# A change to a kernel

A Trainium2 kernel in raw Bass. Each change is traced through the code before it is run; then its result is given, and at the end why.

## The inputs

From the reference program:

~~~python
kernel_name = 'mk_decoder_postln_d1_seqx_r4_331bc4'
~~~

The reference program's inputs, by name, type and shape:

~~~text
x: float32 [16, 112, 1024]
ctx_4096: float32 [16, 375, 1024]
L0_attn_Wqkv: float32 [1024, 768]
L0_attn_bqkv: float32 [768]
L0_attn_Wo: float32 [256, 1024]
L0_attn_bo: float32 [1024]
L0_xattn_Wq: float32 [1024, 1024]
L0_xattn_bq: float32 [1024]
L0_xattn_Wk: float32 [1024, 1024]
L0_xattn_bk: float32 [1024]
L0_ffn_gate_qweight: int32 [128, 2752]
L0_ffn_gate_scales: float32 [8, 2752]
L0_ffn_gate_qzeros: int32 [8, 344]
L0_ffn_gate_g_idx: int32 [1024]
L0_ffn_up_qweight: int32 [128, 2752]
L0_ffn_up_scales: float32 [8, 2752]
L0_ffn_up_qzeros: int32 [8, 344]
L0_ffn_up_g_idx: int32 [1024]
L0_ffn_down_qweight: int32 [344, 1024]
L0_ffn_down_scales: float32 [21, 1024]
L0_ffn_down_qzeros: int32 [21, 128]
L0_ffn_down_g_idx: int32 [2752]
~~~

## The kernel

This version passes the check below. Parts that the changes do not touch are left out, as marked.

~~~python
from contextlib import ExitStack
import numpy as np
import concourse.bass as bass
from concourse import mybir
F32 = mybir.dt.float32
F16 = mybir.dt.float16
BF16 = mybir.dt.bfloat16
I32 = mybir.dt.int32
U32 = mybir.dt.uint32
ALU = mybir.AluOpType
ACT = mybir.ActivationFunctionType
AX = mybir.AxisListType
RMAX = bass.bass_isa.ReduceOp.max
P = 128
EPS = 1e-5
PASSES = ((0, 0), (0, 1), (1, 0))
def decoder_layer(nc, t_in, out):
    x_d, ctx_d = t_in["x"], t_in["ctx_4096"]
    NB, S, D = x_d.shape
    CTX = ctx_d.shape[1]
# ... lines 21 to 24 left out
    KC = D // P
    HC = HD // P
    GB = 4
    NG = NB // GB
    TG = GB * S
    NT = NB * S
    NI = -(-FF // P)
    FP = NI * P
# ... lines 33 to 35 left out
    CP = [min(P, CTX - c * P) for c in range(-(-CTX // P))]
    CC = len(CP)
    XS = 1024.0
# ... lines 39 to 43 left out
    assert NG == 4 and NB % GB == 0 and TG <= 512 and D == 2 * HALF and NI % 2 == 0 and TT % 2 == 0 and KC == 8 and LASTC == P // 2
    assert 4 * GU == 32 and 3 * GD <= 64 and GD <= 32 and FF // 8 * GU == 64 * QZ and GU * FF % P == 0 and FF % 64 == 0
    x1_d = nc.dram_tensor("x1_scratch", (NT, D), F32).ap()
    x2_d = nc.dram_tensor("x2_scratch", (NT, D), F32).ap()
    x1p_d = nc.dram_tensor("x1_parts_scratch", (NT, 2 * D), F16).ap()
    wd_d = nc.dram_tensor("down_weights_scratch", (NI - 2, P, 2 * D), F16).ap()
    h_d = nc.dram_tensor("h_scratch", (TT, P, NI, 2, P), F16).ap()
# ... lines 51 to 54 left out
    with ExitStack() as ctx:
# ... lines 56 to 61 left out
        def carve(byte, shape, dt):
            size = {F32: 4, I32: 4, U32: 4, F16: 2, BF16: 2}[dt]
            n = int(np.prod(shape)) * size
            assert byte % 4 == 0 and n % 4 == 0 and byte + n <= ARENA, (byte, n)
            v = arena[:, byte // 4:(byte + n) // 4]
            if dt is not F32:
                v = v.bitcast(dt)
            if len(shape) == 2:
                v = v.rearrange("p (a b) -> p a b", b=shape[1])
            elif len(shape) == 3:
                v = v.rearrange("p (a b c) -> p a b c", b=shape[1], c=shape[2])
            elif len(shape) == 4:
                v = v.rearrange("p (a b c d) -> p a b c d", b=shape[1], c=shape[2], d=shape[3])
            return v
        at_x2t = 0
        at_tab = at_x2t + KC * NT * 4
        at_rest = at_tab + 4 * 2 * D + 2 * FP + 2 * 2 * D
        at_xs = at_rest
        at_xt = at_xs + 2 * D * 4
        at_yo = at_xt + KC * TG * 4
        at_gt = at_yo + 2 * D * 4
        at_m = at_gt + KC * TG * 4
        at_ctx = at_m + KC * D * 4
        at_ctxt = at_ctx + 3 * CC * D * 4
        CTXP = CC * P
        at_pt3 = at_ctxt + KC * CTXP * 4
        at_ub = at_pt3 + CC * S * 4
        x2t = carve(at_x2t, [2, KC, NT], F16)
        wk = carve(at_x2t, [KC, D], F32)
        wq = [carve(at_x2t + KC * D * 4 + i * KC * P * 4, [KC, P], F32) for i in range(2)]
        sel = [carve(at_tab + m * 4 * P, [2, P], BF16) for m in range(2)]
        tabc = [carve(at_tab + 8 * P + s * 8 * P, [2, 2 * P], BF16) for s in range(2)]
        selc = carve(at_tab + 24 * P, [P], BF16)
        tab_d = carve(at_tab + 28 * P, [D], BF16)
        xr3 = carve(at_tab + 28 * P + 2 * D, [2, D], F32)
        g_f = carve(at_tab + 28 * P + 10 * D, [2 * S], F32)
        x1p = carve(at_tab + 28 * P + 2 * D, [2, 2, D], F16)
        assert at_tab + 28 * P + 10 * D + 8 * S <= at_rest
        yo = carve(at_yo, [2, D], F32)
        xtp = carve(at_xt, [2, KC, TG], F16)
        gtp = carve(at_gt, [2, KC, TG], F16)
        acc_u = carve(at_ctxt, [D], F32)
        part = carve(at_ctxt + 4 * D, [D], F32)
        acc_v = carve(at_ub, [D], F32)
        qkt = carve(at_gt, [2 * HC, TG], F32)
        pr = carve(at_gt + 2 * HC * TG * 4, [GB, S], F32)
        pt = carve(at_gt + (2 * HC + 1) * TG * 4, [GB, S], F32)
        otp = carve(at_gt + (2 * HC + 2) * TG * 4, [2, HC, TG], F16)
        m32 = carve(at_m - 8 * D, [KC, D], F32)
        mp = carve(at_m, [KC, 2, D], F16)
        wqkv = carve(at_m - 2 * 3 * HD * 4, [KC, 3 * HD], F32)
        wqp = carve(at_m, [KC, 2, 3 * HD], F16)
        wo = carve(at_xs, [HC, D], F32)
        wop = carve(at_m + KC * 3 * HD * 4, [HC, 2, D], F16)
        xs = carve(at_ctx, [GB, D], F32)
        v_sb = carve(at_ctx + GB * D * 4, [GB, HD], F32)
# ... lines 118 to 128 stand in the diff
        at_tmp = at_ctx + (GB + 2) * D * 4 + HD * 4
        idx_b = carve(at_tmp, [2, D], BF16)
        idx_w = carve(at_tmp + 4 * D, [FF], BF16)
        assert at_tmp + 4 * D + 2 * FF <= at_ctxt
        at_low = at_x2t + (KC * D + 2 * KC * P) * 4
        flat = [t_in[f"L0_ffn_{m}_scales"].shape[0] * t_in[f"L0_ffn_{m}_scales"].shape[1] // P
                for m in ("gate", "up", "down")]
        NFL = sum(flat)
        at_fl = [sum(flat[:m]) for m in range(4)]
        s_all = carve(at_low, [NFL], F32)
        parts = carve(at_low + 4 * NFL, [3, NFL], BF16)
        NZ = [QZ, GD * D // 8 // P]
        qz = [carve(at_low + 10 * NFL + 4 * sum(NZ[:m]), [NZ[m]], U32) for m in range(2)]
        at_zi = at_low + 10 * NFL + 4 * sum(NZ)
        z_int = [carve(at_zi + 32 * sum(NZ[:m]), [8 * NZ[m]], U32) for m in range(2)]
        at_zb = at_zi + 32 * sum(NZ)
        z_bf = [carve(at_zb + 16 * sum(NZ[:m]), [8 * NZ[m]], BF16) for m in range(2)]
        at_ix = at_zb + 16 * sum(NZ)
        NX = (2 * KC, FF // 64)
        x_int = [carve(at_ix + 8 * sum(NX[:m]), [NX[m]], I32) for m in range(2)]
        x_neg = [carve(at_ix + 8 * sum(NX[:m]) + 4 * NX[m], [NX[m]], F32) for m in range(2)]
        at_xb = at_ix + 8 * sum(NX)
        x_bf = [carve(at_xb, [NX[0]], BF16), carve(at_xb + 2 * NX[0], [NX[1] + 1], BF16)]
        sel_w = carve(at_xb + 2 * sum(NX) + 2, [FP], BF16)
        assert at_xb + 2 * sum(NX) + 2 + 2 * FP <= at_tab
        SUMS = KC * NT * 4
        xsum = [carve(at_rest + i * SUMS // 2, [2, KC, NF], F16) for i in range(2)]
        at_f = at_rest + SUMS
        wgu = [None, None]
        wgu[0] = carve(at_f, [4 * OPS, 2, P], F16)
        at_f += OPS * 8 * P * 2
        wf32 = carve(at_f, [OPS * HALF], F32)
# ... lines 161 to 168 stand in the diff
        at_f += NT * 4
        wgu[1] = carve(at_f, [4 * OPS, 2, P], F16)
        at_spare = at_f + 8 * D
        at_f += OPS * 8 * P * 2
        wds = [carve(at_f + i * 4 * D, [2, D], F16) for i in range(2)]
        at_f += 8 * D
        h_f = carve(at_f, [TG], F32)
        g_a = [carve(at_f + (1 + i) * TG * 4, [TG], F32) for i in range(2)]
        g_b, g_c, g_d = [carve(at_f + (3 + i) * TG * 4, [TG], F32) for i in range(3)]
        g_act = g_a[0]
        up_c = wf32[:, D:D + TG]
        assert at_f + 6 * TG * 4 <= ARENA and at_f + 2 * TG * 4 <= ARENA - 4 * D
        at_pair = at_tab + 28 * P + 2 * D
        xab = [carve(at_pair + i * 4 * D, [D], F32) for i in range(2)]
        tsum = [wf32[:, 4 * HALF:4 * HALF + D], carve(ARENA - 4 * D, [D], F32)]
        xabp = [carve(at_spare, [2, D], F16), carve(at_pair + 8 * D, [2, D], F16)]
        assert at_pair + 12 * D <= at_rest
        NWT = 14
        wdt = [carve(at_rest + (1 - k) * SUMS // 2, [NWT // 2, 2, D], F16) for k in range(2)]
        wdb = carve(at_x2t + 16 * D, [NI - 2 - NWT, 2, D], F16)
        assert NWT * 4 * D <= SUMS and 16 * D + (NI - 2 - NWT) * 4 * D <= at_tab
# ... lines 190 to 195 left out
        ht = [carve(at, [NI, 2, P], F16) for at in (at_pair, at_rest + SUMS)]
        assert NI * 4 * P <= at_rest - at_pair and NI * 4 * P <= OPS * 8 * P * 2
# ... lines 198 to 220 left out
        cmx, cm1, pwc = col("cmx", CC + 1), col("cm1"), col("pwc")
        fc, il, ia = col("fc", GB), col("il", GB), col("ia", GB)
# ... lines 223 to 227 left out
        assert used[0] <= 192, used[0]
# ... lines 229 to 235 left out
        s_w0 = sem("wqkv_low_chunks_in"); s_w1 = sem("wqkv_high_chunks_in"); s_wo = sem("wo_in")
# ... lines 237 to 249 left out
        s_ch = sem("ctx_hi_ready"); s_cl = sem("ctx_lo_ready"); s_cm = sem("ctx_max_ready")
# ... lines 251 to 269 left out
        s_cx = [sem(f"ctx_chunk{c}_in") for c in range(CC)]
        s_ct = [sem(f"ctxT_slot{i}_in") for i in range(2)]; s_due = sem("ctxT_due")
        s_g = sem("g_in_psum"); s_ge = sem("g_copied"); s_re = sem("row_term_ready")
        s_l = sem("logits_in_psum"); s_le = sem("logits_copied"); s_rb = sem("row_term_with_biases")
        s_lm = sem("logit_max")
        s_ex3 = sem("exp3_done"); s_rc3 = sem("recip3_ready")
        s_pt3 = sem("p3T_in_psum"); s_ph = sem("p3T_hi_ready"); s_pl = sem("p3T_lo_ready")
        s_at = sem("attended_in_psum")
        s_y3 = sem("sum3_ready"); s_hi = sem("x2_hi_ready"); s_lo = sem("x2_lo_ready")
        s_x2t = sem("x2T_in"); s_x2f = sem("x2_f32_permuted")
        s_qw = [sem(f"qw_in{i}") for i in range(2)]; s_tc = [sem(f"tabc_in{i}") for i in range(2)]
        s_qd = sem("qw_down_in")
        s_ga = sem("gather_in_psum"); s_wf = sem("weights_f32_ready"); s_dq = sem("dequant_step")
        s_z = sem("no_low_part"); s_wh = sem("weights_hi_ready"); s_wl = sem("weights_lo_ready")
        s_uo = sem("last_up_copied"); s_gp = sem("gate_in_psum"); s_up = sem("up_in_psum")
        s_si = sem("silu_ready"); s_hf = sem("h_f32_ready"); s_hh = sem("h_hi_ready"); s_hl = sem("h_lo_ready")
        s_ho = [sem(f"h_out{i}") for i in range(2)]
        s_ht = [sem(f"hT_in{i}") for i in range(2)]; s_h0 = sem("hT_of_tile0_in")
        s_xf = [sem(f"x2_in{i}") for i in range(2)]
        s_d = sem("down_in_psum"); s_y5 = sem("sum5_ready"); s_n5 = sem("rows5_normalised")
        s_fin = [sem(f"final_out{i}") for i in range(2)]
        s_pr, PR0 = s_qk, 2 * HC * NG
        s_cp, CP0 = s_qke, 2 * HC * NG
        s_ad, AD0 = s_w, 2 * NB
        s_cmb, CM0 = s_oh, HC * NG
        s_tx, TX0 = s_xr[0], 8 * NB
        s_tb, TB0 = s_xb, NB
        s_th, TH0 = s_ol, HC * NG
        s_tl, TL0 = s_woh, HC
        s_tt, TT0 = s_xs[0:2], 16 * NG
        s_wds, WS0 = s_xs[2:4], 16 * NG
        s_wdl, WL0 = s_x1t[0:6], 32
        s_hlast, HL0 = s_x1t[6], 32
        block = ctx.enter_context(nc.Block())
        def rows(ap, n):
            return ap[bass.ds(n * S, S), :]
        x_rows = x_d.rearrange("b s d -> (b s) d")
        NLN = 2 * NB
        NGATHER = 3 * NI - 1
        def down_no(i):
            if isinstance(i, int) and i >= NI - 2:
                return NGATHER - NI + i
            return 3 * i + 4
        def is_last(i):
            return isinstance(i, int) and i == NI - 1
        def chunk_in(n, c):
            return (32 if c == CC - 1 else 16) * (n + 1)
        def known(n, limit):
            return isinstance(n, int) and n < limit
        def batches(g, has):
# ... lines 320 to 325 stand in the diff
            return psum[:, 0:2048] if known(q, 2) else psum[:, 2048:4096]
        def mixed_banks(s, b):
            return [bk[(2 * s + 3 * b + k) % 4][:, 0:TG] for k in range(4)]
        NPAIR = NB // 2
        def pair(i, k):
            return [2 * i + k] if i < NP and k < 2 else []
        MIXED_ORDER = (2, 0, 3, 1)
        def half_of(p, i):
            t = MIXED_ORDER[p] if mixed(i) else p
            return t, t // 2, p < 2 if mixed(i) else p % 2 == 0
        T = {}
        @block.vector
        def _(dve):
            for i in range(2):
                dve.sem_inc(s_yout[i], 16)
                dve.sem_inc(s_x1o[i], 16)
                dve.sem_inc(s_ho[i], 32)
                dve.sem_inc(s_fin[i], 16)
            dve.sem_inc(s_hf, 2)
            dve.sem_inc(s_hl, 1)
            dve.sem_inc(s_hh, 1)
            def norm_stats(y, k, summed, first):
# ... lines 348 to 352 left out
                dve.sem_inc(s_seen, 1)
# ... lines 354 to 370 left out
            def x_max(g):
                for b in range(GB):
                    dve.wait_ge(s_xs[b], 16 * g + 16)
                dve.tensor_reduce(xmx[0:S, :], xs[0:S, :, :].rearrange("p b d -> p (b d)"), AX.X, ALU.max,
                                  apply_absolute_value=True).then_inc(s_xm, 1)
            def x_factor(g):
                k = [0]
                def step(ins):
                    ins.then_inc(s_xf1, 1)
# ... lines 380 to 382 left out
                if known(g, 1):
                    w_step(dve.tensor_reduce(xmr, bk[4][:, 0:P], AX.X, ALU.max))
# ... lines 385 to 388 left out
            def group_factors(g):
                k = [0]
                def step(ins):
                    ins.then_inc(s_gf, 1)
# ... lines 393 to 399 left out
            def self_attention(g, more, beside=()):
# ... lines 401 to 409 left out
                dve.tensor_reduce(mx1[0:S, :], bk[2][0:S, 0:TG].rearrange("p (b k) -> p b k", b=GB), AX.X,
# ... lines 411 to 458 left out
            def step(ins):
                ins.then_inc(s_t, 1)
                steps[0] += 1
                dve.wait_ge(s_t, steps[0])
            def table_rows():
                dve.wait_ge(s_tin[0], 144)
                for m in range(3):
                    step(dve.tensor_reduce(amx[:, m:m + 1], s_all[:, at_fl[m]:at_fl[m + 1]], AX.X, ALU.max,
# ... lines 467 to 474 left out
            def row_numbers():
# ... lines 476 to 496 left out
                for j in range(8):
                    step(dve.memset(four[:, j:j + 1].bitcast(U32), 15 << (4 * j)))
            def table_parts():
# ... lines 500 to 525 left out
                for s in range(2):
                    step(dve.memset(tabc[s].rearrange("p a b -> p (a b)").bitcast(U32), 0))
                step(dve.memset(tab_d.bitcast(U32), 0))
# ... lines 529 to 539 left out
            def w_step(ins):
                ins.then_inc(s_wf1, 1)
# ... lines 542 to 548 left out
            def wo_split():
                dve.wait_ge(s_wo, 16)
                dve.tensor_reduce(wmx[:, 2:3], wo.rearrange("p c n -> p (c n)"), AX.X, ALU.max,
# ... lines 552 to 560 left out
            def w_max(h):
                dve.wait_ge((s_w0, s_w1)[h], 16)
                dve.tensor_reduce(wmx[:, h:h + 1], wqkv[:, h * KC // 2:(h + 1) * KC // 2, :].rearrange("p c f -> p (c f)"),
                                  AX.X, ALU.max, apply_absolute_value=True).then_inc(s_wm, 1)
            w_step(dve.memset(xmx, 0.0))
            w_step(dve.memset(xmb, 0.0))
            for b in range(GB):
                dve.wait_ge(s_xs[b], 16)
                w_step(dve.tensor_reduce(xmb[0:S, b:b + 1], xs[0:S, b, :], AX.X, ALU.max, apply_absolute_value=True))
            dve.tensor_reduce(xmx, xmb, AX.X, ALU.max).then_inc(s_xm, 1)
# ... lines 571 to 576 left out
            w_step(dve.tensor_reduce(wmr[:, 0:1], bk[5][:, 0:2 * P], AX.X, ALU.max))
# ... lines 578 to 589 left out
            w_step(dve.tensor_reduce(abv, vb_b, AX.X, ALU.max, apply_absolute_value=True))
# ... lines 591 to 593 left out
            self_attention(1, True, (table_rows,))
            self_attention(2, True)
            self_attention(NG - 1, False)
            def slot_fills(n, b):
                return 8 * (n - b % 2) + 16
            def row_term(n, b):
                dve.wait_ge(s_xr3[b % 2], slot_fills(n, b))
                dve.tensor_tensor_reduce(psum[0:S, 0:D], xr3[0:S, b % 2, :], u_b[0:S, :], 1.0, 0.0,
                                         ALU.mult, ALU.add, rr[0:S, b:b + 1]).then_inc(s_re, 1)
            def softmax_in(n, b):
                dve.wait_ge(s_re, n + 1)
                dve.tensor_scalar(rr[0:S, b:b + 1], rr[0:S, b:b + 1], c0[0:S, :], D ** -0.5, ALU.add,
                                  ALU.mult).then_inc(s_rb, 1)
                dve.wait_ge(s_l, n + 1)
                dve.wait_ge(s_rb, n + 1)
                dve.tensor_scalar(sp_[0:S, 0:CTX], bk[5][0:S, 0:CTX], il[0:S, b:b + 1], rr[0:S, b:b + 1],
# ... lines 610 to 618 stand in the diff
                    dve.wait_ge(s_cs, n + 1)
                    dve.tensor_reduce(cm1, cmx, AX.X, ALU.max).then_inc(s_cm, 1)
            def context_largest(n):
                dve.wait_ge(s_cr, n + 1)
                dve.tensor_reduce(pwc, rows_of_max[0 if known(n, 2) else 1], AX.X, ALU.max).then_inc(s_cf, 1)
            def context_factor(n, b, undo=True):
                k = [1]
                def step(ins):
                    ins.then_inc(s_cf, 1)
                    k[0] += 1
                    dve.wait_ge(s_cf, 4 * n + k[0])
                dve.wait_ge(s_cf, 4 * n + 1)
                step(dve.tensor_scalar(pwc.bitcast(I32), pwc.bitcast(I32), 0x7F800000, None, ALU.bitwise_and))
                if undo:
                    dve.tensor_scalar(il[:, b:b + 1], pwc, ig, None, ALU.mult)
                dve.tensor_scalar(ia[:, b:b + 1], pwc, 2.0 ** -14 / XS, None, ALU.mult)
                step(dve.reciprocal(fc[:, b:b + 1], pwc))
# ... lines 636 to 642 stand in the diff
                for c in range(CC):
                    ins = dve.scalar_tensor_tensor(pt3[0:CP[c], 1, c, :], bk[4][0:CP[c], c * P:c * P + S], XS,
                                                   pt3[0:CP[c], 0, c, :], ALU.mult, ALU.subtract)
                ins.then_inc(s_pl, 1)
            def masked(q, kind, s, e):
                if kind < 2:
                    w = wf32[:, kind * D:(kind + 1) * D]
                    dve.wait_ge(s_qw[s], 32 * (e + 1))
                    if not isinstance(q, int) or q >= 2:
                        dve.wait_ge(s_wh, q - 1)
                        dve.wait_ge(s_wl, q - 1)
                    words = qw_first if known(q, 2) else qw[s]
                    dve.tensor_tensor(w.bitcast(U32).rearrange("p (j n) -> p j n", j=8),
                                      words[kind].unsqueeze(1).to_broadcast([P, 8, P]),
                                      four.bitcast(U32).unsqueeze(2).to_broadcast([P, 8, P]),
                                      ALU.bitwise_and).then_inc(s_dq, 1)
                else:
                    w = wbuf_d
                    dve.wait_ge(s_qd, 16 * (NI + 1) if is_last(e) else 16 * (e + 1))
                    dve.tensor_scalar(w.bitcast(U32), w.bitcast(U32), nib.bitcast(U32), 15,
                                      ALU.logical_shift_right, ALU.bitwise_and).then_inc(s_dq, 1)
            def scaled(q, kind, done=None):
# ... lines 665 to 672 left out
                dve.tensor_tensor(w, w.bitcast(U32), zeros, ALU.subtract).then_inc(s_dq, 1)
# ... lines 674 to 714 left out
                    dve.scalar_tensor_tensor(y[:, cols], bk[6 + h][0:S, :], rc3[0:S, b:b + 1],
                                             xr3[0:S, b % 2, cols], ALU.mult, ALU.add).then_inc(s_y3, 1)
            def normalise(n, b, beside=None):
                y = yo[0:S, b % 2, :]
                norm_stats(y, NB + n, s_y3, 2 * n + 1)
                if beside is not None:
                    context_lo(beside, (b + 2) % GB, 0)
                norm_apply(y, NB + n, s_n)
            def cross_attention(g, more):
                for b, n, has in batches(g, more):
                    if not known(n, 1):
                        normalise(n - 1, (b + 3) % GB, n + 1 if has(1) else None)
                        if has(1):
                            context_lo(n + 1, (b + 1) % GB, 1)
                    softmax_in(n, b)
# ... lines 730 to 742 stand in the diff
                        hidden(0, 0)
                    add_attended(n, b)
                    if known(n, NB) and n == NB - 2:
                        dequant(1, 1, 0, 0)
                    if has(2):
                        context_largest(n + 2)
                        context_factor(n + 2, (b + 2) % GB)
            k = [0]
            def factor_step(ins):
                ins.then_inc(s_fs, 1)
                k[0] += 1
                dve.wait_ge(s_fs, k[0])
            def largest_of_m(lo, hi, to):
                dve.wait_ge(s_me, 2 + hi)
                factor_step(dve.tensor_reduce(mgp[:, to:to + 1], m32[:, lo:hi, :].rearrange("p a b -> p (a b)"), AX.X,
                                              ALU.max, apply_absolute_value=True))
            x1_lo(NB - 1, GB - 1)
            dve.memset(cxp[0][96:P, CC - 1, :, :], 0.0)
# ... lines 761 to 767 stand in the diff
            dve.memset(cxp[1][96:P, CC - 1, :, :], 0.0)
            context_largest(0)
            context_factor(0, 0, False)
            largest_of_m(0, 5, 0)
# ... lines 772 to 778 stand in the diff
            dve.tensor_reduce(mag[:, 0:1], mgp, AX.X, ALU.max).then_inc(s_mm, 1)
            dve.wait_ge(s_v2e, 1)
            dve.tensor_reduce(mag[:, 1:2], v2, AX.X, ALU.max, apply_absolute_value=True).then_inc(s_mm, 1)
            dve.wait_ge(s_mf, 1)
            factor_step(dve.tensor_scalar(magr[:, 0:1], magr[:, 0:1], LOW, None, ALU.max))
            factor_step(dve.scalar_tensor_tensor(magr[:, 1:2], magr[:, 0:1], 1024.0, magr[:, 1:2], ALU.mult, ALU.add))
            factor_step(dve.tensor_scalar(pwg.bitcast(I32), magr.bitcast(I32), 0x7F800000, None, ALU.bitwise_and))
            factor_step(dve.reciprocal(mag, pwg))
            factor_step(dve.tensor_scalar(fm, mag[:, 0:1], 2.0 ** 14, None, ALU.mult))
            FM = k[0]
            factor_step(dve.tensor_scalar(kg, pwg[:, 0:1], mag[:, 1:2], 1 / XS, ALU.mult, ALU.mult))
            factor_step(dve.tensor_scalar(v2s, v2, mag[:, 1:2], 2.0 ** 14, ALU.mult, ALU.mult))
            factor_step(dve.tensor_scalar(ig, pwg[:, 1:2], 2.0 ** -28 * D ** -0.5, None, ALU.mult))
            T["fm"], T["g"] = FM, k[0]
            dve.tensor_scalar(il[:, 0:1], ia[:, 0:1], ig, XS * 2.0 ** 14, ALU.mult, ALU.mult)
            for c in reversed(range(KC)):
# ... lines 795 to 800 left out
            for c in range(CC):
# ... lines 802 to 940 left out
        def _(pool):
            pool.memset(ident[:], 1.0).then_inc(s_cc, 1)
            pool.memset(mhalf, -0.5).then_inc(s_const, 1)
            pool.iota(rowid.bitcast(I32), pattern=[[0, 1]], base=0, channel_multiplier=1).then_inc(s_const, 1)
            pool.memset(ones[:], 1.0).then_inc(s_const, 1)
            pool.wait_ge(s_cc, 1)
            pool.affine_select(out=ident[:], in_=ident[:], compare_op=ALU.is_equal, fill=0.0, base=0,
# ... lines 948 to 951 left out
            def x_largest(g):
                pool.wait_ge(s_xm, g + 1)
                pool.sem_inc(s_seen2, 1)
# ... lines 955 to 988 left out
            def m_chunk(e, i):
# ... lines 990 to 993 left out
                for k, w in enumerate((D // 2, D // 4, D // 8)):
                    pool.wait_ge(s_uc, 4 * m + k + 1)
                    to = part[:, 0:w] if w > P else acc_u[:, bass.ds(m * P, P)]
                    pool.tensor_tensor(to, part[:, 0:w], part[:, w:2 * w], ALU.add).then_inc(s_uc, 1)
                pool.wait_ge(s_uc, 4 * m + 4)
                pool.tensor_tensor(part, wk[:, bass.ds(m, 1), :].rearrange("p o d -> p (o d)"),
                                   bqc[:, bass.ds(m, 1)].to_broadcast([P, D]), ALU.mult).then_inc(s_pu, 1)
# ... lines 1001 to 1003 left out
                pool.sem_inc(s_seen2, 1)
# ... lines 1005 to 1011 left out
            def x2_lo(n):
                pool.wait_ge(s_hi, n + 1)
                pool.tensor_tensor(x2p[0:S, 1, :], x2f[0:S, :], x2p[0:S, 0, :], ALU.subtract).then_inc(s_lo, 1)
# ... lines 1015 to 1018 left out
            def low_part(q, s, kind, sums=False):
                pool.wait_ge(s_wh, q + 1)
                if kind == 2:
                    ins = pool.tensor_tensor(wds[s][:, 1, :], wbuf_d, wds[s][:, 0, :], ALU.subtract)
                elif sums:
                    low_of_operands(s, 4, OPS)
                    ins = low_of_operands(s, 2, 4)
                else:
                    ins = low_of_operands(s, 2 * kind, 2 * kind + 2)
                ins.then_inc(s_wl, 1)
            def cross_attention(g, more):
                for b, n, has in batches(g, more):
                    if not known(n, 1):
                        inverse_std(NB + n - 1, S)
                    if has(2):
# ... lines 1034 to 1039 left out
                    if has(2):
# ... lines 1041 to 1104 left out
        def _(act):
            act.sem_inc(s_me, 2)
            def x_hi(g, places):
                for k in places:
                    act.wait_ge(s_xt, KC * g + k + 1)
                    act.activation(xtp[:, 0, KC - 1 - k, :], bk[xt_bank[k % 4]][:, 0:TG], ACT.Identity, scale=fx).then_inc(s_xh, 1)
            def x1_hi(n, b, filled):
                act.wait_ge(s_n, n + 1)
                act.wait_ge(s_x1o[b % 2], 16 * filled)
                act.activation(x1p[0:S, b % 2, 0, :], yo[0:S, b % 2, :], ACT.Identity, scale=XS).then_inc(s_x1h, 1)
            def self_attention(g, more):
                act.wait_ge(s_gf, 5 * g + 5)
                for f in range(2 * HC):
                    act.wait_ge(s_qk, 2 * HC * g + f + 1)
                    act.activation(qkt[:, f, :], bk[2 + f % 2][:, 0:TG], ACT.Identity, scale=kq,
# ... lines 1120 to 1122 left out
                if known(g, 1):
                    act.wait_ge(s_wf1, T["fwo"])
                    for c in range(HC):
                        act.activation(wop[:, c, 0, :], wo[:, c, :], ACT.Identity, scale=fww[:, 1:2]).then_inc(s_woh, 1)
# ... lines 1127 to 1133 left out
                for c in range(HC):
                    act.wait_ge(s_o, HC * g + c + 1)
                    act.activation(otp[:, 0, c, :], bk[3 - c][:, 0:TG], ACT.Identity, scale=fo).then_inc(s_oh, 1)
# ... lines 1137 to 1143 left out
            for k in range(KC):
# ... lines 1145 to 1147 left out
                act.activation(wqp[:, c, 0, :], wqkv[:, c, :], ACT.Identity, scale=fww[:, 0:1]).then_inc(s_wph, 1)
# ... lines 1149 to 1154 left out
            def m_chunk(e, i, more):
                act.wait_ge(s_m, 2 * e + i + 1)
                if more:
                    act.wait_ge(s_uc, 4 * (2 * e + i) + 1)
                    act.dma_start(wq[i], wq_v[:, :, bass.ds((2 * e + 2 + i) * P, P)]).then_inc(s_wq[i], 16)
                act.activation(m32[:, bass.ds(2 * e + i, 1), :].rearrange("p a b -> p (a b)"),
                               psum[:, i * 1024:(i + 1) * 1024], ACT.Identity).then_inc(s_me, 1)
            def g_out(k, y, q):
                act.wait_ge(s_g, k + 1)
                act.activation(gtp[:, 0, y, q * 2 * S:(q + 1) * 2 * S], bk[2 + y % 2][:, 0:2 * S], ACT.Identity,
                               scale=kg, bias=v2s[:, y:y + 1])
                if not known(k, 1):
                    act.wait_ge(s_gl, k)
                act.activation(g_f, bk[2 + y % 2][:, 0:2 * S], ACT.Identity, scale=kg,
                               bias=v2s[:, y:y + 1]).then_inc(s_ge, 1)
# ... lines 1170 to 1176 stand in the diff
                if not known(n, 1):
                    act.wait_ge(s_lo, n)
                act.activation(x2f[0:S, :].rearrange("p (c q) -> p c q", c=KC),
                               yo[0:S, b % 2, :].rearrange("p (q c) -> p c q", c=KC), ACT.Identity,
                               scale=XF).then_inc(s_x2f, 1)
                if not known(n, 1):
                    act.wait_ge(s_x2t, 16 * n)
                act.wait_ge(s_x2f, n + 1)
                act.activation(x2p[0:S, 0, :], x2f[0:S, :], ACT.Identity).then_inc(s_hi, 1)
            def probs_hi(n):
                act.wait_ge(s_pt3, n + 1)
                for c in range(CC):
                    ins = act.activation(pt3[0:CP[c], 0, c, :], bk[4][0:CP[c], c * P:c * P + S], ACT.Identity, scale=XS)
                ins.then_inc(s_ph, 1)
            def high_of_operands(s, lo, hi):
                return act.activation(wgu[s][:, lo * 4:hi * 4, 0, :],
                                      wf32[:, lo * HALF:hi * HALF].rearrange("p (c n) -> p c n", n=P), ACT.Identity)
            def high_part(q, s, kind, stored=None):
                act.wait_ge(s_wf, q + 1)
                if kind == 2:
                    if stored is not None:
                        act.wait_ge(s_wds[s], WS0 + 16 * stored)
                    act.activation(wds[s][:, 0, :], wbuf_d, ACT.Identity).then_inc(s_wh, 1)
                else:
                    high_of_operands(s, 2 * kind, 2 * kind + 2).then_inc(s_wh, 1)
            def hidden_hi(i, p):
# ... lines 1203 to 1207 left out
                act.activation(h_st[0:n, 0, t * TG:(t + 1) * TG], h_f[0:n, :], ACT.Identity).then_inc(s_hh, 1)
            def hidden(i, t):
# ... lines 1210 to 1214 left out
                if joint:
                    act.activation(up_c[0:n, :], bk[t % 2][P - n:P, 0:TG], ACT.Identity).then_inc(s_uo, 1)
                hidden_hi(i, t)
            def cross_attention(g, more):
                for b, n, has in batches(g, more):
# ... lines 1220 to 1222 left out
                    if has(2):
                        g_out(KC + 4 * n + 1, 4 * (b % 2) + 1, 1 - b // 2)
                    probs_hi(n)
                    if has(2):
# ... lines 1227 to 1234 left out
                    if has(2):
                        g_out(KC + 4 * n + 3, 4 * (b % 2) + 3, 1 - b // 2)
                        act.wait_ge(s_at, 2 * n + 2)
                        for c in range(CC):
                            context_hi(n + 2, (b + 2) % GB, c)
                    if has(3):
# ... lines 1241 to 1247 left out
            for c in range(CC):
# ... lines 1249 to 1251 left out
            act.activation(v2, bk[6][:, 0:KC], ACT.Identity)
            act.activation(c0[0:S, :], bk[6][0:S, KC:KC + 1], ACT.Identity).then_inc(s_v2e, 1)
            act.wait_ge(s_fs, T["fm"])
            act.wait_ge(s_me, KC + 2)
            for c in reversed(range(KC)):
                if c < KC - 2:
                    act.wait_ge(s_ml, KC - 2 - c)
                act.activation(mp[:, c, 0, :], m32[:, c, :], ACT.Identity, scale=fm).then_inc(s_mh, 1)
# ... lines 1260 to 1262 left out
            for y in range(KC):
# ... lines 1264 to 1266 left out
                if y < CC:
# ... lines 1268 to 1275 left out
            def sum_hi(p):
                for i in (1, 0):
# ... lines 1278 to 1280 left out
                    act.activation(xabp[i][0:S, 0, :], tsum[i][0:S, :], ACT.Identity, scale=XF).then_inc(s_th, 1)
# ... lines 1282 to 1314 left out
            def first_copied(i, v, b, bank):
                act.wait_ge(s_pr, PR0 + 7 * v + 1)
                act.wait_ge(s_hf, 4 * i + 2 * b)
                act.activation(g_a[b], bank[0], ACT.Identity).then_inc(s_cp, 1)
# ... lines 1319 to 1350 left out
        def _(pe):
# ... lines 1352 to 1476 left out
            def logits(n, b):
                pe.wait_ge(s_ct[b % 2], 16 * CC * (n // 2 + 1))
                if b % 2 == 0:
                    pe.wait_ge(s_gl, KC + 4 * n)
                product(bk[5][0:S, 0:CTX], [(gtp[:, w, c, b * S:(b + 1) * S], cxt[b % 2][:, a, c, 0:CTX])
                                            for c in range(KC) for w, a in PASSES]).then_inc(s_l, 1)
            def probs_t(n):
# ... lines 1484 to 1486 left out
                for r in range(CC):
                    mm = pe.transpose(bk[4][0:CP[r], r * P:r * P + S], sp_[0:S, r * P:r * P + CP[r]],
                                      ident[0:S, 0:S])
                mm.then_inc(s_pt3, 1)
            def attended(n, b):
# ... lines 1492 to 1497 left out
                for h in range(2):
                    product(bk[6 + h][0:S, :], [(pt3[0:CP[r], w, r, :], cxp[b % 2][0:CP[r], r, a, h * HALF:(h + 1) * HALF])
                                                for r in range(CC) for w, a in PASSES]).then_inc(s_at, 1)
            def free_banks(q):
                if not isinstance(q, int) or q > 0:
# ... lines 1503 to 1572 left out
            def gather_down(q, i):
                pe.wait_ge(s_sc, 16 * (i + 1))
                free_banks(q)
                for h in range(2):
                    for k, base in enumerate((2048, 3072)):
                        rows_ = slice(64 * k, 64 * k + 64)
                        mm = pe.matmul(psum[:, base + h * HALF:base + (h + 1) * HALF], selc[rows_, :],
# ... lines 1580 to 1599 left out
            WEIGHTS = dict(G1=0, G2=1, S3=2, U2=3, S1=4, S2=5, S4=6)
# ... lines 1601 to 1607 left out
            def seventh(out, s, weights, rows_, b):
                at = 4 * WEIGHTS[weights]
                product(out, [(wgu[s][:, at + c, w, :], rows_operand(rows_, a, c, b))
# ... lines 1611 to 1698 left out
        def _(sp):
# ... lines 1700 to 1702 left out
            for h, landed in enumerate((s_w0, s_w1)):
# ... lines 1704 to 1708 left out
            for m, name in enumerate(("gate", "up", "down")):
                sp.dma_start(s_all[:, at_fl[m]:at_fl[m + 1]], t_in[f"L0_ffn_{name}_scales"].rearrange(
                    "g n -> (g n)").rearrange("(p c) -> p c", p=P)).then_inc(s_tin[0], 16)
                zeros = t_in[f"L0_ffn_{name}_qzeros"].rearrange("g n -> (g n)").bitcast(U32)
# ... lines 1713 to 1755 left out
            sp.wait_ge(s_t, T["idx"])
            for m in range(2):
                sp.dma_start(idx_d[m * D:(m + 1) * D].rearrange("(p c) -> p c", p=P),
                             x_bf[0][:, m * KC:(m + 1) * KC]).then_inc(s_ixo, 16)
            sp.dma_start(idx_d[2 * D:].rearrange("(p c) -> p c", p=64), x_bf[1][0:64, 0:NX[1]]).then_inc(s_ixo, 16)
            self_attention(NG - 2, False, True)
            sp.wait_ge(s_ixo, 48)
            for m in range(2):
                for r in range(4):
                    sp.dma_start(idx_b[32 * r:32 * r + 32, m, 0:D - r],
                                 idx_d[m * D + r:(m + 1) * D].partition_broadcast(32)).then_inc(s_tin[1], 16)
            sp.dma_start(idx_w, idx_d[2 * D:].partition_broadcast(P)).then_inc(s_tin[1], 16)
            self_attention(NG - 1, False, False)
            for i in range(2):
                sp.wait_ge(s_yout[i], 16 * (NB // 2 + 1))
# ... lines 1771 to 1790 stand in the diff
                for m in range(2):
                    sp.dma_start(tabr_d[m, k * GU:(k + 1) * GU, :].rearrange("g n -> (g n)").rearrange("(p c) -> p c", p=P),
                                 parts[:, k, at_fl[m]:at_fl[m + 1]]).then_inc(s_tabo, 16)
                sp.dma_start(dtab_d[k * GD:(k + 1) * GD, :].rearrange("g n -> (g n)").rearrange("(p c) -> p c", p=P),
                             parts[:, k, at_fl[2]:]).then_inc(s_tabo, 16)
            for m in range(2):
                sp.dma_start(tabr_d[m, 3 * GU:, :].rearrange("g n -> (g n)").rearrange("(p c) -> p c", p=64),
                             z_bf[0][64 * m:64 * m + 64, :]).then_inc(s_tabo, 16)
            sp.dma_start(dtab_d[3 * GD:, :].rearrange("g n -> (g n)").rearrange("(p c) -> p c", p=P),
                         z_bf[1]).then_inc(s_tabo, 16)
            sp.wait_ge(s_t, T["sel"])
            sp.dma_start(seld_d.rearrange("i q c -> q i c"), sel_w.rearrange("p (i c) -> p i c", c=P)).then_inc(s_selo, 16)
            sp.wait_ge(s_tabo, 16 * 12)
            sp.dma_start(tab_d[0:3 * GD, :], dtab_d[0:3 * GD, :]).then_inc(s_tin[2], 16)
            sp.dma_start(tab_d[64:64 + GD, :], dtab_d[3 * GD:, :]).then_inc(s_tin[2], 16)
            for i in range(2):
                sp.wait_ge(s_x1o[i], 16 * (NB // 2 + 1))
            for n in range(2):
                load_residual(n, n)
# ... lines 1810 to 1816 stand in the diff
            sp.wait_ge(s_selo, 16)
            load_x1t(0)
            sp.wait_ge(s_ub, 1)
            for c in range(CC):
                load_cxt(c, 0)
            for q in range(1, 5):
                load_x1t(q)
            def store_x2(n, s):
                sp.wait_ge(s_n, NB + n + 1)
                sp.dma_start(rows(x2_d, n), yo[0:S, s, :]).then_inc(s_yout[s], 16)
            def load_x2t(n):
                sp.wait_ge(s_lo, n + 1)
                sp.dma_start_transpose(x2t.rearrange("p l k t -> p (l k) t")[:, :, bass.ds(n * S, S)],
                                       x2p[0:S, :, :].rearrange("p l d -> p (l d)")).then_inc(s_x2t, 16)
            def load_chunk(i, s, w):
                for m, name in enumerate(("gate", "up")):
                    to = qw[s][m][:, 0:w] if w == P else qw[s][0][:, m * w:(m + 1) * w]
                    if known(i, 1):
                        to = qw_first[m]
                    sp.dma_start(to, t_in[f"L0_ffn_{name}_qweight"][:, bass.ds(i * P, w)].bitcast(
                        U32)).then_inc(s_qw[s], 16)
                for r in range(4):
                    for lo, hi in ((0, 3 * GU), (3 * GU, 4 * GU)):
                        at = 0 if lo == 0 else P
                        sp.dma_start(tabc[s][32 * r + lo:32 * r + hi, :, at:at + w],
                                     tabr_d[:, lo:hi, bass.ds(i * P, w)].rearrange("m g c -> g m c")).then_inc(s_tc[s], 16)
            def cross_attention(g, more):
                for b, n, has in batches(g, more):
# ... lines 1845 to 1854 stand in the diff
                        if not known(n, 1):
# ... lines 1856 to 1861 stand in the diff
                    if not has(1):
                        sp.wait_ge(s_l, NB)
                        load_chunk(1, 1, P)
                    if not known(n, 1):
                        load_x2t(n - 1)
                    if has(2):
                        sp.wait_ge(s_y3, 2 * (n + 1))
                        load_residual(n + 2, (b + 2) % GB)
                    if known(n, 3):
                        load_x1t(5 + n)
            cross_attention(0, True)
            with sp.Fori(1, NG - 1) as g:
                cross_attention(g, True)
            cross_attention(NG - 1, False)
            def load_down(i, w):
                rows8 = t_in["L0_ffn_down_qweight"][bass.ds(i * (P // 8), w // 8), :]
                for at in range(0, P, w):
                    sp.dma_start(wbuf_d.bitcast(I32)[at:at + w, :], rows8.unsqueeze(1).to_broadcast([w // 8, 8, D])
                                 ).then_inc(s_qd, 16)
                sp.dma_start(selc, seld_d[bass.ds(i, 1)].rearrange("o q c -> q (o c)")).then_inc(s_sc, 16)
# ... lines 1882 to 1884 left out
            def store_wd(i, s):
                sp.dma_start(wd_d[bass.ds(i, 1)].rearrange("o p x -> p (o x)"),
# ... lines 1887 to 1904 left out
            def store_h(i, u):
                half = slice(u * TT // 2, (u + 1) * TT // 2)
                for l in range(2):
                    of = h_st[:, l, u * NT // 2:(u + 1) * NT // 2].rearrange("p (t c) -> p t c", c=P)
                    to = h_d[half, :, bass.ds(i, 1), l, :].rearrange("t p o c -> p t (o c)")
# ... lines 1910 to 1945 left out
            def mixed_chunk(i, s, w_next):
# ... lines 1947 to 1950 left out
                sp.sem_inc(s_due, 1)
# ... lines 1952 to 1955 left out
                for u, p in ((1, 2), (0, 3)):
                    sp.wait_ge(s_hh, 4 * i + p + 2)
                    sp.wait_ge(s_hl, 4 * i + p + 2)
                    sp.sem_inc(s_due, 1)
# ... lines 1960 to 1984 left out
            def load_tile(tile, s):
                most = (2 * NI - 1) * P
                sp.dma_start(ht[s].rearrange("p i l c -> p (i l c)")[:, 0:most],
                             h_d[bass.ds(tile, 1)].rearrange("o p i l c -> p (o i l c)")[:, 0:most]).then_inc(s_ht[s], 16)
            def load_x2(tile, s):
                sp.dma_start(xf[s], x2_d[bass.ds(tile * P, P), :]).then_inc(s_xf[s], 16)
# ... lines 1991 to 1994 left out
            def down_tile(tile, s, more):
# ... lines 1996 to 2001 left out
                sp.dma_start(out_rows[bass.ds(tile * P, P), :], yf[s]).then_inc(s_fin[s], 16)
# ... lines 2003 to 2027 left out
~~~

## The check

Each version is built for the chip and then run in the instruction-level simulator with its race detector on. The run must end, and the outputs must be finite and agree with the reference within bounds. A version can fail by a data race, a semaphore race, a deadlock, NaN or inf, wrong values, a read of memory that it has not written, or a refusal by the build. The simulator fills memory that was never written with NaN and refuses most reads of bytes that still belong to an earlier tile. The race detector takes semaphore waits and drains, with what follows from them, as order. Queue order serves between TensorE's matmuls and transposes, except in the row-tile case below; on another engine it does not order a compute instruction's write after an earlier compute instruction's read, whatever the distance. It also counts as data races, when nothing orders them, two engines on one PSUM bank and 32-partition quadrant, reads included; two matmuls from different row tiles of one tiling mode into one bank and quadrant; and two Pool instructions in which different Q7 cores both read or both write the same 16 partitions, the cores being counted from each operand's start partition. A wait on an engine's compute instruction covers its earlier compute instructions. Most reads of SBUF or PSUM bytes last written under another tensor's name are refused, padding included.

## Change 1, to the kernel above

~~~diff
--- before.py
+++ after.py
@@ -118,11 +118,14 @@
         bo_b = carve(at_ctx + (GB + 1) * D * 4, [D], F32)
         vb_b = carve(at_ctx + (GB + 2) * D * 4, [HD], F32)
         xr = carve(at_ctxt, [2, D], F32)
-        x2p = carve(at_xs, [2, D], F16)
-        x2f = carve(at_xs + 4 * D, [D], F32)
-        cx = carve(at_ctx, [CC, D], F32)
+        SPARE = at_tab + 28 * P + 10 * D + 8 * S
+        over = SPARE + 4 * D - at_rest
+        assert 0 <= over and over % 32 == 0
+        x2p = carve(at_xs + over, [2, D], F16)
+        x2f = carve(at_xs + over + 4 * D, [D], F32)
+        cx = [carve(at_ctx + c * 4 * D, [D], F32) for c in range(CC)] + [carve(SPARE, [D], F32)]
         cxp = [carve(at_ctx + (1 + i) * CC * D * 4, [CC, 2, D], F16) for i in range(2)]
-        cxt = [carve(at, [2, KC, CTXP], F16) for at in (at_ctxt, at_xt)]
+        cxt = [carve(at, [2, KC, CTXP], F16) for at in (at_ctxt, at_xt + over)]
         x1t = x2t
         pt3 = carve(at_pt3, [2, CC, S], F16)
         u_b = carve(at_ub, [D], F32)
@@ -161,8 +164,8 @@
         at_f += OPS * HALF * 4
         qw = [[carve(at_f + (s * 2 + m) * 4 * P, [P], U32) for m in range(2)] for s in range(2)]
         at_f += 16 * P
-        qw_first = [carve(at_xt + KC * CTXP * 4 + m * 4 * P, [P], U32) for m in range(2)]
-        assert at_xt + KC * CTXP * 4 + 8 * P <= at_yo
+        qw_first = [carve(at_xt + over + KC * CTXP * 4 + m * 4 * P, [P], U32) for m in range(2)]
+        assert at_xt + over + KC * CTXP * 4 + 8 * P <= at_yo
         wbuf_d = carve(at_f, [D], F32)
         at_f += 4 * D
         h_st = carve(at_f, [2, NT], F16)
@@ -320,6 +323,8 @@
             for b in range(GB):
                 n = g * GB + b
                 yield b, n, (lambda k, b=b: has or b + k < GB)
+        def chunk_of(b, c):
+            return cx[(CC * b + c) % 4]
         def mixed(i):
             return not isinstance(i, int) or NP <= i < NI - 1
         def strips_of(q):
@@ -610,9 +615,9 @@
                                   ALU.mult, ALU.add).then_inc(s_le, 1)
                 dve.wait_ge(s_le, n + 1)
                 dve.tensor_reduce(nm3[0:S, :], sp_[0:S, 0:CTX], AX.X, ALU.max, negate=True).then_inc(s_lm, 1)
-            def context_max(n, c):
+            def context_max(n, b, c):
                 dve.wait_ge(s_cx[c], chunk_in(n, c))
-                ins = dve.tensor_reduce(cmx[0:CP[c], c:c + 1], cx[0:CP[c], c, :], AX.X, ALU.max,
+                ins = dve.tensor_reduce(cmx[0:CP[c], c:c + 1], chunk_of(b, c)[0:CP[c], :], AX.X, ALU.max,
                                         apply_absolute_value=True)
                 if c == CC - 1:
                     ins.then_inc(s_cs, 1)
@@ -636,7 +641,7 @@
                 step(dve.tensor_scalar(fc[:, b:b + 1], fc[:, b:b + 1], 2.0 ** 14, None, ALU.mult))
             def context_lo(n, b, c):
                 dve.wait_ge(s_ch, CC * n + c + 1)
-                dve.scalar_tensor_tensor(cxp[b % 2][0:CP[c], c, 1, :], cx[0:CP[c], c, :], fc[0:CP[c], b:b + 1],
+                dve.scalar_tensor_tensor(cxp[b % 2][0:CP[c], c, 1, :], chunk_of(b, c)[0:CP[c], :], fc[0:CP[c], b:b + 1],
                                          cxp[b % 2][0:CP[c], c, 0, :], ALU.mult, ALU.subtract).then_inc(s_cl, 1)
             def probs_lo(n):
                 dve.wait_ge(s_ph, n + 1)
@@ -730,13 +735,13 @@
                     if has(1) and not known(n, 1):
                         context_lo(n + 1, (b + 1) % GB, 2)
                     if has(2):
-                        context_max(n + 2, 0)
+                        context_max(n + 2, (b + 2) % GB, 0)
                     if has(1):
                         row_term(n + 1, (b + 1) % GB)
                     probs_lo(n)
                     if has(2):
-                        context_max(n + 2, 1)
-                        context_max(n + 2, 2)
+                        context_max(n + 2, (b + 2) % GB, 1)
+                        context_max(n + 2, (b + 2) % GB, 2)
                     if known(n, NB) and n == NB - 2:
                         dequant(0, 0, 0, 0)
                     if known(n, NB) and n == NB - 1:
@@ -761,7 +766,7 @@
             factor_step(dve.memset(cmx, 0.0))
             factor_step(dve.memset(cmx[:, CC:], LOW))
             for c in range(CC):
-                context_max(0, c)
+                context_max(0, 0, c)
             row_numbers()
             table_parts()
             select()
@@ -772,7 +777,7 @@
             for c in range(CC):
                 context_lo(0, 0, c)
             for c in range(CC):
-                context_max(1, c)
+                context_max(1, 1, c)
             largest_of_m(5, 7, 1)
             context_largest(1)
             largest_of_m(7, 8, 2)
@@ -1170,7 +1175,7 @@
             def context_hi(n, b, c):
                 if c == 0:
                     act.wait_ge(s_cf, 4 * n + 4)
-                act.activation(cxp[b % 2][0:CP[c], c, 0, :], cx[0:CP[c], c, :], ACT.Identity,
+                act.activation(cxp[b % 2][0:CP[c], c, 0, :], chunk_of(b, c)[0:CP[c], :], ACT.Identity,
                                scale=fc[0:CP[c], b:b + 1]).then_inc(s_ch, 1)
             def x2_hi(n, b):
                 act.wait_ge(s_n, NB + n + 1)
@@ -1771,20 +1776,17 @@
             def load_residual(n, b):
                 sp.dma_start(xr3[0:S, b % 2, :], rows(x1_d, n)).then_inc(s_xr3[b % 2], 16)
             ctx_rows = ctx_d.rearrange("b s d -> (b s) d")
-            def load_ctx(n, c):
+            def load_ctx(n, b, c):
                 base = n * CTX + c * P
                 if c < CC - 1:
-                    sp.dma_start(cx[:, c, :], ctx_rows[bass.ds(base, P), :]).then_inc(s_cx[c], 16)
+                    sp.dma_start(chunk_of(b, c), ctx_rows[bass.ds(base, P), :]).then_inc(s_cx[c], 16)
                     return
                 even = CP[c] // 16 * 16
-                sp.dma_start(cx[0:even, c, :], ctx_rows[bass.ds(base, even), :]).then_inc(s_cx[c], 16)
-                sp.dma_start(cx[even:CP[c], c, :], ctx_rows[bass.ds(base + even, CP[c] - even), :]).then_inc(s_cx[c], 16)
-            def next_ctx(n):
-                for c in range(CC):
-                    if not (isinstance(n, int) and n == 0):
-                        sp.wait_ge(s_cl, CC * (n - 1) + c + 1)
-                    load_ctx(n, c)
-            next_ctx(0)
+                sp.dma_start(chunk_of(b, c)[0:even, :], ctx_rows[bass.ds(base, even), :]).then_inc(s_cx[c], 16)
+                sp.dma_start(chunk_of(b, c)[even:CP[c], :], ctx_rows[bass.ds(base + even, CP[c] - even), :]).then_inc(s_cx[c], 16)
+            for c in range(CC):
+                load_ctx(0, 0, c)
+            load_ctx(1, 1, 0)
             store_parts(NB - 1, (NB - 1) % 2)
             sp.wait_ge(s_t, T["parts"])
             for k in range(3):
@@ -1810,7 +1812,9 @@
             def load_cxt(c, s):
                 sp.dma_start_transpose(cxt[s].rearrange("p l k t -> p (l k) t")[:, :, c * P:(c + 1) * P],
                                        cxp[s][:, c, :, :].rearrange("p l d -> p (l d)")).then_inc(s_ct[s], 16)
-            next_ctx(1)
+            for c in range(1, CC):
+                sp.wait_ge(s_cl, c)
+                load_ctx(1, 1, c)
             sp.wait_ge(s_m, KC)
             sp.wait_ge(s_uc, 4 * KC)
             sp.wait_ge(s_pu, 2 * KC)
@@ -1845,10 +1849,9 @@
                     if known(n, NB) and n == NB - 2:
                         load_chunk(0, 0, P)
                     for c in range(CC):
-                        if has(1):
-                            sp.wait_ge(s_cl, CC * (n + 1) + c + 1)
                         if has(2):
-                            load_ctx(n + 2, c)
+                            sp.wait_ge(s_cl, CC * (n + 1) + c)
+                            load_ctx(n + 2, (b + 2) % GB, c)
                         if c == 0 and not known(n, 1):
                             store_x2(n - 1, (b + 1) % 2)
                     if has(1):
@@ -1856,6 +1859,8 @@
                             sp.wait_ge(s_l, n)
                         else:
                             sp.wait_ge(s_v, 2 * NG)
+                        sp.sem_inc(s_due, 1)
+                        sp.wait_ge(s_cl, CC * (n + 2))
                         sp.sem_inc(s_due, 1)
                         for c in range(CC):
                             load_cxt(c, (b + 1) % 2)
~~~

### Trace

1. Hunks in order.
 - (a) `SPARE`/`over` are added. `x2p`, `x2f` and `cxt[1]` move up by `over`. `cx` becomes a list of four slots, three at `at_ctx` and one at `SPARE`.
 - (b) `qw_first` moves by `over`, with a new assert.
 - (c) `chunk_of(b, c)` = `cx[(CC*b+c) % 4]`.
 - (d) `context_max`, `context_lo` and `context_hi` use `chunk_of`, and their calls pass `b`.
 - (e) `load_ctx` takes `b`. `next_ctx` is gone, and `load_ctx(1, 1, 0)` is issued right after the three loads of batch 0.
 - (f) The later `next_ctx(1)` becomes chunks 1 and 2, with waits `s_cl >= c`.
 - (g) In the loop, the wait before a load drops from `CC*(n+1)+c+1` to `CC*(n+1)+c`.
 - (h) An additional `s_due` increment and a wait `s_cl >= CC*(n+2)` come before `load_cxt`.

2. Space. KC == 8 with P = 128 gives D = 1024. `at_rest` = at_tab + 12D + 2*FP. The old assert `at_pair + 12 * D <= at_rest` needs 2*FP >= 2D + 28P = 5632. Taking FP = 2816 (NI = 22), `SPARE` = at_tab + 13824 + 8S and `over` = 8S, a multiple of 32 for S a multiple of 4. FF itself is in left-out lines. The new assert on `qw_first` is 8S + 12288 + 1024 <= 128S, so S >= 111. S = 112 or 128 satisfies it, and the old assert with TT even already points at those. Nothing printed makes the build refuse.

3. Who else owns the moved bytes? `x2p` ends at at_xs+over+4D, where `x2f` starts. `x2f` ends at at_xs+over+8D = at_xt+over, where `cxt[1]` starts. `qw_first` follows and ends before `at_yo`. These bytes were `xtp`, which is dead after self-attention. Adjacent, with no overlap.

4. Is `SPARE` free when the first load lands? It covers [at_rest-4096+8S, at_rest+8S). Below it, `g_f` ends exactly at `SPARE`, and `x1p`/`xr3` end at at_tab+28P+10D, lower still. Above `at_rest` lay `wo`, read only for group 0. SP has passed `sp.wait_ge(s_yout[i], 16 * (NB // 2 + 1))`, so all rows of self-attention are out, and these depend on `wop`. Later owners, such as `xabp[1]` and `xsum[0]`, belong to the phase after cross-attention. No memory clash is seen.

5. Slot recycling, with CC = 3 (`context_lo(n + 1, (b + 1) % GB, 2)` ends a batch). Chunk number s = 3n+c sits in slot s % 4, and since 3*4 % 4 = 0, b can stand for n. The predecessor in the slot is s-4, whose lo brings `s_cl` to s-3.
 - For (1,1): s = 4, wait `s_cl >= 1`. Correct.
 - For (1,2): s = 5, wait 2. Correct.
 - For (n+2, c): s-3 = 3n+3+c = `CC * (n + 1) + c`. Correct for n = 0, for n = 7 and for the last has(2) trip n = 13.
 The lo waits on `s_ch`, so the ACT read is covered. The max on DVE precedes the lo, and a wait on an engine's compute instruction covers its earlier compute instructions. The buffers themselves are protected.

6. Semaphores of the loads. The old code put `sp.wait_ge(s_cl, CC * (n - 1) + c + 1)` in front of every load after batch 0. That wait protected the bytes and also kept load (n, c) from incrementing `s_cx[c]` until the consumer of (n-1, c) had passed its own wait. Which counts can now mix?
 - `load_ctx(0, 0, 0)` does `.then_inc(s_cx[0], 16)` with target slot 0.
 - `load_ctx(1, 1, 0)` does `.then_inc(s_cx[0], 16)` with target slot 3, and no wait lies between them.
 - DVE `context_max(0, 0, 0)` does `dve.wait_ge(s_cx[0], 16)`, `chunk_in(0, 0)` being 16.

7. Does queue order rescue this? Both DMAs are issued from SP. The Trainium skill's page on DMA bandwidth and descriptors says that completion is not FIFO per issuing engine. Each DMA's increments come from up to 16 engines that finish independently, and two DMAs in flight on one semaphore can fill an earlier wait. So 16 may be made up of some increments of (0,0) and some of (1,0) while part of slot 0 is not in. Nothing between issue and wait separates them: DVE waits on nothing that proves (0,0) complete alone, and SP does not pause. The wait for 16 can be met by different increments.

8. Do the other counters close? `s_cx[1]`: (1,1) waits `s_cl >= 1`, which is lo(0,0). It follows `context_max(0, 0, 1)` on DVE, because all three maxima come before the `context_lo` loop. Ordered. `s_cx[2]`: (1,2) behaves likewise. In the loop, (n+2, 0) waits for lo(n, 2), which stands before `context_max(n+1, ..., 0)` on DVE. For n >= 1, SP passed `sp.wait_ge(s_y3, 2 * (n + 1))` one trip earlier, and the `s_y3` increments of `add_attended` come after that max, so it closes. For n = 0 there is no earlier trip: `s_cl >= 3` is lo(0,2), ahead of `context_max(1, 1, 0)` and its wait for 32. The printed lines do not show whether an SP wait proves that one passed. It may be a second, weaker instance on the same `s_cx[0]`.

9. Deadlock? (1,1) and (1,2) wait on lo of batch 0, which needs only batch 0. In the loop, `s_cl >= CC*(n+2)` needs lo of n+1, whose chunks were loaded a trip earlier. No cycle is visible. The waiters on `s_due`, if any, are left out, so the effect of its extra increment cannot be decided.

10. Operands of the changed instructions keep their shapes: [CP, D] fp32 from SBUF starting at partition 0. `cx[even:CP[c]]` is a DMA destination as before. Legal.

11. Weighing. Addresses and slot reuse hold. The first fault is `s_cx[0]`: two loads in flight share it, and the DVE wait for 16 cannot tell them apart. It lies in straight-line code on every schedule, before cross-attention begins. Possibly the same gap would be labelled a data race on slot 0, since the wait no longer proves that load done, but the root is the shared counter. The forecast is a semaphore race.

Verdict before the run: it fails with a semaphore race (chance of passing: 9 in 100).

### Result

The version failed with a semaphore race.

~~~text
SemaphoreRace: DVE (I-715) waits for semaphore $202 ctx_chunk0_in >= 16, which can be met by SP (I-10646) (incremented it to 16) and also by SP (I-10650) (incremented it to 32): on hardware the wait may pass after either.
~~~

## Trying a fix

Steps 6 and 7 found it: DVE's `ctx_chunk0_in >= 16` is the batch 0 wait, SP I-10646 is `load_ctx(0, 0, 0)` reaching 16, and SP I-10650 is `load_ctx(1, 1, 0)` reaching 32. Step 8's possible gap before the third such load is closed too.

~~~diff
--- before.py
+++ after.py
@@ -1787,4 +1787,5 @@
             for c in range(CC):
                 load_ctx(0, 0, c)
+            sp.wait_ge(s_cx[0], 16)
             load_ctx(1, 1, 0)
             store_parts(NB - 1, (NB - 1) % 2)
@@ -1816,4 +1817,5 @@
                 sp.wait_ge(s_cl, c)
                 load_ctx(1, 1, c)
+            sp.wait_ge(s_cx[0], 32)
             sp.wait_ge(s_m, KC)
             sp.wait_ge(s_uc, 4 * KC)
~~~

Each later load on `s_cx[0]` now starts after the increments that the earlier DVE wait counts, so it cannot help meet 16 or 32. The third load is covered by the second new wait, later ones by `s_y3`. Both waits need only loads already issued, so no cycle arises. What remains is left-out code: consumers of `s_due`, or an older owner of the `SPARE` bytes. Chance of passing: 79 in 100.

The patched version passed the check.

The pass shows that with the two waits in place the reported race is gone and that the check finds no other fault; the patched version was not run on a chip. The patch cures the fault: each wait puts a load on `s_cx[0]` after the increments counted before it. It gives up the overlap of the loads (0,0) and (1,0). A counter per slot would be another place. No run tested the second wait alone.

## Why change 1 failed

For a wait for at least a count, an increment that it does not count but that could help meet it must be ordered after the wait or after the increments that it counts. The check reports a breach as a semaphore race; the Trainium skill's DMA page gives the hardware reason. DVE could therefore reduce a partly landed chunk; a chip would be exposed to harm. Before the change, `sp.wait_ge(s_cl, CC * (n - 1) + c + 1)` held the load back until the earlier chunk was consumed.

The trace in hindsight. Steps 6 and 7 decided it.

Step 3 is partly false: "These bytes were `xtp`". `x2p` and `x2f` run from at_xs+over to at_xt+over, so all but the last `over` bytes lie below `xtp`, which starts at at_xt; `wo` starts at at_xs. The absence of overlap still holds.

Step 2 assumed FP = 2816 and, through the left-out definition of TT, S = 112 or 128; the patched version keeps the layout and builds.

Step 8's possible second instance, load (2,0) against the wait for 32 on `s_cx[0]`, was not reported: the run of change 1 stopped at the race on 16, and the only other run had both waits. The step rests partly on left-out lines, and the runs neither confirm nor refute it. The `s_due` doubt of step 9 closes only in that the patched version keeps the added increment and passes.

To carry over. When a ring of buffers gets more slots so that loads issue earlier, check each completion semaphore as well as the bytes: two loads in flight must not count on one semaphore that a wait reads at an intermediate value.
